# A change to a kernel

A Trainium2 kernel in raw Bass. Each change is traced through the code before it is run; then its result is given, and at the end why.

## The inputs

From the reference program:

~~~python
kernel_name = 'mk_vit_tower_postln_d2_tok_img1024_r4_d89858'
~~~

The reference program's inputs, by name, type and shape:

~~~text
x: float32 [16, 96, 96, 3]
L0_tok_W_proj: float32 [256, 768]
L0_tok_b_proj: float32 [256]
L0_tok_pos_emb: float32 [36, 256]
L0_attn_Wk: float32 [256, 256]
L0_attn_Wq: float32 [256, 256]
L0_attn_Wv: float32 [256, 256]
L0_attn_Wu: float32 [256, 256]
L0_attn_kln_w: float32 [16]
L0_attn_kln_b: float32 [16]
L0_attn_qln_w: float32 [16]
L0_attn_qln_b: float32 [16]
L0_ffn_cn_w1: float32 [256, 256]
L0_ffn_cn_b1: float32 [256]
L0_ffn_cn_w2: float32 [256, 128]
L0_ffn_cn_b2: float32 [128]
L0_ffn_cn_w3: float32 [128, 64]
L0_ffn_cn_b3: float32 [64]
L0_ffn_cn_w4: float32 [64, 1]
L0_ffn_cn_b4: float32 [1]
L0_ffn_gc_w1: float32 [256, 128]
L0_ffn_gc_b1: float32 [128]
L0_ffn_gc_w2: float32 [128, 64]
L0_ffn_gc_b2: float32 [64]
L0_ffn_gc_w3: float32 [64, 1]
L0_ffn_gc_b3: float32 [1]
L0_ffn_adaptive_range: float32 [1]
L1_attn_Wq: float32 [256, 256]
L1_attn_bq: float32 [256]
L1_attn_Wk: float32 [256, 256]
L1_attn_bk: float32 [256]
L1_attn_Wv: float32 [256, 256]
L1_attn_bv: float32 [256]
L1_attn_Wo: float32 [256, 256]
L1_attn_bo: float32 [256]
L1_ffn_Wr: float32 [256, 64]
L1_ffn_br: float32 [64]
L1_ffn_Wup: float32 [64, 256, 64]
L1_ffn_bup: float32 [64, 64]
L1_ffn_Wgate: float32 [64, 256, 64]
L1_ffn_bgate: float32 [64, 64]
L1_ffn_Wdown: float32 [64, 64, 256]
L1_ffn_bdown: float32 [64, 256]
~~~

## The kernel

This version passes the check below. Parts that the changes do not touch are left out, as marked.

~~~python
from contextlib import ExitStack
import numpy as np
import concourse.bass as bass
from concourse import mybir
F32 = mybir.dt.float32
F32R = mybir.dt.float32r
ALU = mybir.AluOpType
ACT = mybir.ActivationFunctionType
AX = mybir.AxisListType
P = 128
B, SEQ, E = 16, 36, 256
NT = B * SEQ
HALF = NT // 2
EC = E // P
KD = 768 // P
HEADS, HD = 16, 16
HPC = P // HD
QP = 64
QT = NT // 4
POOL_HEADS = (2,0)
DVE_HEADS = 5
PAIRS = B // 2
TRI = 3
NTRI = 6
TT, TTN = 96, 6
NX, XH = 64, 64
XP = NX // 2
GROUP = 64
NG = NT // GROUP
NGH = (NG + 1) // 2
BUDGET = NG * 16
EPS = 1e-5
NEG = -1e30
CYCLES = 3
WU = 2 * XP
WS = 4
HS = 4
HEAD = 1
LAG = 2
AHEAD = 3
TURN = {"scores": 6, "shift": 40, "sums": 48, "groups": 51, "selected": 65, "counts": 74, "total": 98}
FB = 3
FP = 2
CST = {}
# ... lines 45 to 47 left out
    def put(name, a):
        nonlocal at
        full = np.zeros((P, a.shape[1]), np.float32)
        full[:a.shape[0]] = a
        CST[name] = (at, a.shape[1])
        parts.append(full)
        at += a.shape[1]
# ... lines 55 to 75 left out
    half = HD // 2
# ... lines 77 to 82 left out
CONST = _constants()
PAR = ["kln_w", "kln_b", "qln_w", "qln_b", "b_proj", "b_proj1", "cn_b1", "cn_b11", "cn_b2", "cn_b3", "cn_b4",
       "gc_b1", "gc_b2", "gc_b3", "ar", "bq", "bq1", "bk", "bk1", "bv", "bv1", "bo", "bo1"]
PCOL = {n: i for i, n in enumerate(PAR)}
NPAR = len(PAR)
SHUFFLE = [p - 8 if p % 16 >= 8 else p + 8 for p in range(32)]
def build(nc, d, out):
    ctx = ExitStack()
    with ctx:
        def sb(name, shape, dt=F32):
            return ctx.enter_context(nc.sbuf_tensor(name, shape, dt))
        def sem(name):
            return ctx.enter_context(nc.semaphore(name))
        ps = ctx.enter_context(nc.psum_tensor("ps", [P, 8, 512], F32))
# ... lines 97 to 105 left out
        w_in = into[:, 4 * EC * E:].rearrange("p (u c n) -> p u c n", c=EC, n=P)
# ... lines 107 to 109 left out
        wr = sb("wr", [P, EC, NX])
# ... lines 111 to 114 left out
        wdown = sb("wdown", [P, XP, E])
        ha = sb("ha", [P, EC, NT])
# ... lines 117 to 120 left out
        kc = res
        def part(area, at, *shape, rows=P):
            n = int(np.prod(shape))
            flat = area[0:rows, at:at + n]
            if len(shape) == 1:
                return flat
            axes = "abcd"[:len(shape)]
            return flat.rearrange(f"p ({' '.join(axes)}) -> p {' '.join(axes)}",
                                  **{x: k for x, k in zip(axes[1:], shape[1:])})
# ... lines 130 to 132 left out
        kb = part(big, 0, EC, HPC, NT)
# ... lines 134 to 138 left out
        scal = sb("scal", [P, 2, HPC])
# ... lines 140 to 161 left out
        lg = part(tmp, 0, TTN, NX, rows=TT)
# ... lines 163 to 192 left out
        fs_dram = nc.dram_tensor("fs_dram", (NX, NT), F32, kind="Internal").ap()
# ... lines 194 to 199 left out
        before = xc[:].rearrange("p c n -> p (c n)")[:, 0:2 * NT - NX]
        parts = nc.alloc_sbuf_tensor_at("parts", [P, 2 * EC * NT + WS * 2 * E], F32R, offset=big_at + 4 * 2 * nk * HALF)
        x_hi = parts[:, 0:EC * NT].rearrange("p (c n) -> p c n", c=EC)
        x_lo = parts[:, EC * NT:2 * EC * NT].rearrange("p (c n) -> p c n", c=EC)
        w_parts = parts[:, 2 * EC * NT:].rearrange("p (s part n) -> p s part n", s=WS, part=2)
# ... lines 205 to 209 left out
        def C(name, rows=P):
            a, n = CST[name]
            return cst[0:rows, a:a + n]
        def par_col(name, rows=P):
            return par[0:rows, PCOL[name]:PCOL[name] + 1]
# ... lines 215 to 225 left out
        s_ld_in = sem("s_ld_in")
        s_ld_down = sem("s_ld_down")
# ... lines 228 to 246 left out
        s_kb2_ready = sem("s_kb2_ready")
# ... lines 248 to 250 left out
        s_khat_ready = sem("s_khat_ready")
# ... lines 252 to 254 left out
        s_scal_ready = sem("s_scal_ready")
# ... lines 256 to 274 left out
        s_var_psum = sem("s_var_psum")
        s_sdn_ready = sem("s_sdn_ready")
        s_x_ready = sem("s_x_ready")
# ... lines 278 to 295 left out
        s_lg_psum = sem("s_lg_psum")
# ... lines 297 to 316 left out
        s_ug_psum = sem("s_ug_psum")
        s_ug_ready = sem("s_ug_ready")
        s_hh_ready = sem("s_hh_ready")
        s_xhi_ready = sem("s_xhi_ready")
        s_xlo_ready = sem("s_xlo_ready")
        s_whi_ready = sem("s_whi_ready")
        s_wlo_ready = sem("s_wlo_ready")
# ... lines 324 to 326 left out
        s_y_psum = sem("s_y_psum")
# ... lines 328 to 338 left out
        def hs_(half):
            return slice(half * HALF, (half + 1) * HALF)
        def split(ap):
            return ap.rearrange("p (b t) -> p b t", t=SEQ)
        @block.sync
        def _(sp):
# ... lines 345 to 361 left out
            sp.dma_start(into[:, 4 * EC * E:], d["w_in"]).then_inc(s_ld_in, 16)
            sp.dma_start(wdown[:], d["wdown"]).then_inc(s_ld_down, 16)
            sp.wait_ge(s_u_psum, 2)
            sp.dma_start(wa1[:], d["wa1"]).then_inc(s_ld_a1, 16)
# ... lines 366 to 377 left out
            for i in range(TTN):
                sp.wait_ge(s_out_ready, i + 1)
                sp.dma_start(out[i * TT:(i + 1) * TT, :], ofin[:, i, :]).then_inc(s_stored, 16)
            sp.wait_ge(s_stored, 16 * TTN)
        cw1 = cw[:, 0:2 * E].rearrange("p (c n) -> p c n", c=EC)
        cw2 = cw[:, 2 * E:2 * E + 2 * P].rearrange("p (c n) -> p c n", c=EC)
# ... lines 384 to 388 left out
        def layer_in(layer):
            return ha if layer == 0 else hb
        def outputs_of(i):
            if i == PAIRS:
                return ((PAIRS - 2, 3 * P), (PAIRS - 1, 0))
            return ((i - 2, 3 * P),) if i >= 2 else ()
        def values_of(layer):
            return hb if layer == 0 else ha
        def pass_io(cy):
            return [(hb, res), (res, xc), (xc, res)][cy]
        @block.tensor
        def _(pe):
            def proj(w, x, bank, half_first=True):
                for half in range(2):
                    for c in range(EC):
                        for k in range(EC):
                            ins = pe.matmul(ps[:, bank + 2 * c + half, 0:HALF], w[:, k, c * P:(c + 1) * P],
                                            x[:, k, hs_(half)], start=(k == 0), stop=(k == EC - 1))
                return ins
# ... lines 408 to 424 left out
            def mean(n, half):
                pe.wait_ge(s_r_ready, 2 * n + half + 1)
                for c in range(EC):
                    ins = pe.matmul(ps[:, 6 + half, 0:HALF], C("all_mean"), res[:, c, hs_(half)],
                                    start=(c == 0), stop=(c == EC - 1))
                ins.then_inc(s_mean_psum, 1)
            def variance(n, half):
                pe.wait_ge(s_sqn_ready, 2 * n + half + 1)
                for c in range(EC):
                    ins = pe.matmul(ps[:, 3 * half, 0:HALF], C("all_mean"), sq[:, c, hs_(half)],
                                    start=(c == 0), stop=(c == EC - 1))
                ins.then_inc(s_var_psum, 1)
            def attention(layer):
                x = layer_in(layer)
                w = wa0 if layer == 0 else wa1
                def project_values(half):
                    if layer == 0:
                        pe.wait_ge(s_ld_a0v, 16)
                        pe.wait_ge(s_khat_ready if half else s_kcopy, 2 if half else 1)
                    else:
                        pe.wait_ge(s_qb_ready, 2 * half + 2)
                    for c in range(EC):
                        for k in range(EC):
                            ins = pe.matmul(ps[:, 2 + c if layer == 0 else 4 + half + 2 * c, 0:HALF],
                                            w[:, 2, k, c * P:(c + 1) * P], x[:, k, hs_(half)],
                                            start=(k == 0), stop=(k == EC - 1))
                    ins.then_inc(s_vt_psum, 1)
                def back(m):
                    pe.wait_ge(s_hrs_ready, m + 1)
                    pe.wait_ge(s_vt_ready, 1)
                    for t in (0, 2, 1, 3):
                        if t == 1:
                            pe.wait_ge(s_back_first, 2 * m + 2)
                        for c in range(EC):
                            ins = pe.matmul(ps[:, 4 * m + 2 * (t // 2) + c, (t % 2) * QT:(t % 2 + 1) * QT],
                                            C("head_back")[32 * t:32 * t + 32, c * P:(c + 1) * P],
                                            hrs[32 * t:32 * t + 32, m], start=True, stop=True)
                        ins.then_inc(s_back_psum if t % 2 else s_back_first, 1)
# ... lines 463 to 484 left out
                else:
                    pe.wait_ge(s_ld_a1, 16)
                    for half in range(2):
                        pe.wait_ge(s_x_ready, 3 + half)
                        for m, psum in ((1, s_k1_psum), (0, s_q1_psum)):
                            for c in range(EC):
                                for k in range(EC):
                                    ins = pe.matmul(ps[:, 4 * (1 - m) + 2 * c + half, 0:HALF],
                                                    wa1[:, m, k, c * P:(c + 1) * P], x[:, k, hs_(half)],
                                                    start=(k == 0), stop=(k == EC - 1))
                            ins.then_inc(psum, 1)
                    for half in range(2):
                        project_values(half)
                def scores(n, i):
                    if i == PAIRS // 2 - 1:
                        pe.wait_ge(s_q_ready, 2 * layer + 2)
                    if i == PAIRS // 2:
                        pe.wait_ge(s_kb2_ready, 2 + layer)
                    if i == 1 and layer == 0:
                        pe.wait_ge(s_vt_ready, 2)
                    if i >= 2:
                        pe.wait_ge(s_s_read if layer == 0 else s_sub_ready, n - 1)
                    for j in range(2):
                        b = 2 * i + j
                        for c in range(EC):
                            ins = pe.matmul(ps[QP * j:QP * j + QP, 2 * (i % 2) + c, 0:HPC * SEQ],
                                            qt[:, c, b * SEQ:b * SEQ + QP], kb[:, c, :, b * SEQ:(b + 1) * SEQ],
                                            start=True, stop=True)
                    ins.then_inc(s_s_psum, 1)
                def values(n, i):
                    if i == 0:
                        pe.wait_ge(s_qhat_ready if layer == 0 else s_qb_ready, 2 + 2 * layer)
                    if n:
                        pe.wait_ge(s_vm_ready, n)
                    for j in range(2):
                        pe.wait_ge(s_xr_ready, 2 * n + j + 1)
                        for c in range(EC):
                            ins = pe.transpose(ps[0:TRI * SEQ, 6, j * E + c * P:j * E + c * P + P], xr[:, j, c, :], ident)
                    ins.then_inc(s_v_psum, 1)
# ... lines 524 to 541 left out
                def weigh(n):
                    pe.wait_ge(s_pt_ready, n + 1)
                    pe.wait_ge(s_vm_ready, n + 1)
                    if n:
                        pe.wait_ge(s_o_ready, n)
                    for j in range(2):
                        for t in range(NTRI):
                            a, b_ = TRI * HD * t, min(TRI * HD * (t + 1), E)
                            ins = pe.matmul(ps[QP * j:QP * j + QP, 7, a:b_], pt[:, n % 2, t, QP * j:QP * j + QP],
                                            vm[:, n % 2, j, a:b_], start=True, stop=True)
                    ins.then_inc(s_o_psum, 1)
                def project_out(half):
                    for c in range(EC):
                        for k in range(EC):
                            ins = pe.matmul(ps[:, 2 * half + c, 0:HALF], w[:, 3, k, c * P:(c + 1) * P],
                                            cx[:, k, hs_(half)], start=(k == 0), stop=(k == EC - 1))
                    ins.then_inc(s_u_psum, 1)
# ... lines 559 to 583 left out
            def global_net(layer):
                if layer == 1:
                    pe.wait_ge(s_ld_gc, 16)
                    pe.wait_ge(s_gsum_ready, 1)
                    pe.wait_ge(s_l1r, 1)
                    for k in range(EC):
                        ins = pe.matmul(ps[:, 1, 320:320 + B], gw1[:, k, :], gsum[:, k, :],
                                        start=(k == 0), stop=(k == EC - 1))
                    ins.then_inc(s_g1p, 1)
                elif layer == 2:
                    pe.wait_ge(s_g1r, 1)
                    pe.matmul(ps[0:64, 1, 336:336 + B], gw2, gg1[:], start=True, stop=True).then_inc(s_g2p, 1)
                else:
                    pe.wait_ge(s_g2r, 1)
                    pe.matmul(ps[:, 1, 352:352 + B], gw3, gg2[:], start=True, stop=True).then_inc(s_g3p, 1)
            pe.wait_ge(s_ld_cn, 16)
            for cy in range(CYCLES):
                xin, _ = pass_io(cy)
                for half in range(2):
                    u = 2 * cy + half
                    if cy == 0:
                        pe.wait_ge(s_x_ready, half + 1)
                    else:
                        pe.wait_ge(s_f_ready, u - 1)
# ... lines 608 to 637 left out
            def route(step):
                if step == "scores":
                    pe.wait_ge(s_sc_ready, 1)
                    for i in range(TTN // 2):
                        ins = pe.transpose(ps[:, 3, i * TT:(i + 1) * TT],
                                           sc[:, i, :, :].rearrange("p h e -> p (h e)"), ident[0:TT, 0:TT])
                    ins.then_inc(s_tr_psum, 1)
                elif step == "shift":
                    pe.wait_ge(s_srt_ready, 1)
                    pe.matmul(ps[0:NX, 2, 0:HALF], ident[:, NX:P], srt[:], start=True, stop=True).then_inc(s_sh_psum, 1)
                elif step == "sums":
                    pe.wait_ge(s_st_ready, 1)
                    pe.matmul(ps[:, 1, 0:2 * NG], both, st[:], start=True, stop=True).then_inc(s_st_psum, 1)
                elif step == "groups":
                    pe.wait_ge(s_dg_ready, 1)
                    for j, bank in enumerate((0, 2)):
                        pe.matmul(ps[:, bank, 0:HALF], C("ones", NX),
                                  dg[:].rearrange("p g e -> p (g e)")[:, hs_(j)], start=True, stop=True)\
                          .then_inc(s_g_psum, 1)
                elif step == "selected":
                    pe.wait_ge(s_d_ready, 2)
                    pe.matmul(ps[:, 1, 0:NG], C("same_expert"), sel[:], start=True, stop=True).then_inc(s_d_psum, 1)
                elif step == "counts":
                    pe.wait_ge(s_cnt_ready, nk)
                    pe.matmul(ps[0:NX, 2, 0:nk], C("same_expert")[:, 0:NX], cnt[:, 0:nk], start=True, stop=True)
                    pe.matmul(ps[NX:P, 2, 0:nk], C("same_expert")[:, NX:P], cnt[:, 0:nk], start=True, stop=False)
                    pe.matmul(ps[NX:P, 2, 0:nk], ident[0:NX, 0:NX], cnt[0:NX, nk:2 * nk], start=False, stop=True)\
                      .then_inc(s_cnt_psum, 1)
                elif step == "total":
                    pe.wait_ge(s_mk_ready, 1)
                    pe.matmul(ps[:, 3, 0:HALF], C("same_half"), msc[:], start=True, stop=True).then_inc(s_sum_psum, 1)
            pe.wait_ge(s_ld_wr, 32)
            pe.wait_ge(s_x_ready, 6)
            for i in range(TTN):
                for k in range(EC):
                    ins = pe.matmul(ps[0:TT, 3, i * NX:(i + 1) * NX], ha[:, k, i * TT:(i + 1) * TT], wr[:, k, :],
                                    start=(k == 0), stop=(k == EC - 1))
            ins.then_inc(s_lg_psum, 1)
            pe.wait_ge(s_xhi_ready, 1)
            pe.wait_ge(s_xlo_ready, 1)
            for u in range(WU):
                pe.wait_ge(s_whi_ready, u + 1)
                pe.wait_ge(s_wlo_ready, u + 1)
                if u >= 2:
                    pe.wait_ge(s_ug_ready, u - 1)
                for half in range(2):
                    for step, at in TURN.items():
                        if at == 2 * u + half:
                            route(step)
                    for k in range(EC):
                        for w_part, x_part in ((0, x_hi), (0, x_lo), (1, x_hi)):
                            ins = pe.matmul(ps[:, 4 + 2 * (u % 2) + half, 0:HALF],
                                            w_parts[:, u % WS, w_part, k * P:(k + 1) * P], x_part[:, k, hs_(half)],
                                            start=(k == 0 and w_part == 0 and x_part is x_hi),
                                            stop=(k == EC - 1 and w_part == 1))
                ins.then_inc(s_ug_psum, 1)
            for step, at in TURN.items():
                if at >= 2 * WU:
                    route(step)
            pe.wait_ge(s_fs_ready, 1)
            for p in range(XP):
                pe.wait_ge(s_whi_ready, WU + p + 1)
                pe.wait_ge(s_wlo_ready, WU + p + 1)
                pe.wait_ge(s_hhi_ready, p + 1)
                pe.wait_ge(s_hlo_ready, p + 1)
                for half in range(2):
                    for c in range(EC):
                        for w_part, h_part in ((0, 0), (0, 1), (1, 0)):
                            ins = pe.matmul(ps[:, 2 * c + half, 0:HALF],
                                            w_parts[:, (WU + p) % WS, w_part, c * P:(c + 1) * P],
                                            h_parts[:, p % HS, h_part, hs_(half)],
                                            start=(p == 0 and w_part == 0 and h_part == 0), stop=False)
                ins.then_inc(s_y_psum, 1)
            pe.wait_ge(s_ld_misc, 48)
            for half in range(2):
                for c in range(EC):
                    ins = pe.matmul(ps[:, 2 * c + half, 0:HALF], bdown[NX * half:NX * half + NX, c * P:(c + 1) * P],
                                    fst[NX * half:NX * half + NX, :], start=False, stop=True)
            ins.then_inc(s_y_psum, 1)
            pe.wait_ge(s_y_ready, 1)
            for i in range(TTN):
# ... lines 719 to 724 left out
        def _(act):
            act.preload_act_table(ACT.Sqrt)
            act.memzero(qt[:, :, NT:NT + QP]).then_inc(s_act_n, 1)
            for m in range(2):
                act.wait_ge(s_w_psum, m + 1)
                act.activation(wkc[:, m].rearrange("p c n -> p (c n)"), ps[:, 4 + m, :], ACT.Copy)\
                   .then_inc(s_w_ready, 1)
            def bank4(first, half=None):
                return ps[:, first:first + 4, 0:HALF].rearrange("p (c h) n -> p c h n", c=EC)
            def halves(x):
                return x[:, :, 0:NT].rearrange("p c (h n) -> p c h n", h=2)
            def square(n, half):
                act.wait_ge(s_xc_ready, 2 * n + half + 1)
                act.activation(sq[:, :, hs_(half)], xc[:, :, hs_(half)], ACT.Square).then_inc(s_sqn_ready, 1)
            def deviation(n, half):
                act.wait_ge(s_var_psum, 2 * n + half + 1)
                act.activation(sd[:, 0, hs_(half)], ps[:, 3 * half, 0:HALF], ACT.Sqrt, bias=C("eps"))\
                   .then_inc(s_sdn_ready, 1)
            def attention(layer):
                def spread_keys(half, first, last):
                    for h in range(first, last):
                        for c in range(EC):
                            if layer == 0:
                                ins = act.activation(kb[:, c, h, hs_(half)], kc[:, c, hs_(half)], ACT.Identity,
                                                     bias=scal[:, 1, h:h + 1], scale=scal[:, 0, h:h + 1])
                            else:
                                ins = act.activation(kb[:, c, h, hs_(half)], kc[:, c, hs_(half)], ACT.Copy,
                                                     scale=C("head_of")[:, h:h + 1])
                    return ins
                if layer == 0:
                    act.wait_ge(s_ld_par, 16)
                    act.wait_ge(s_ld_cst, 16)
                    act.wait_ge(s_kcopy, 1)
                    act.activation(sq, kc[:], ACT.Square).then_inc(s_sq_k, 1)
                    act.wait_ge(s_kcopy, 2)
                    act.activation(sd, cx[:], ACT.Square).then_inc(s_sq_q, 1)
                    for m, psum in enumerate((s_kvar, s_qvar)):
                        act.wait_ge(psum, 1)
                        act.activation(hsd[:, m], ps[:, 4 * m, 0:QT], ACT.Sqrt, bias=C("eps")).then_inc(s_hsd_ready, 1)
                    act.wait_ge(s_scal_ready, 1)
                    act.wait_ge(s_khat_ready, 1)
                    spread_keys(0, DVE_HEADS, HPC).then_inc(s_kb_ready, 1)
                    for half in range(2):
                        act.wait_ge(s_qhat_ready, half + 1)
                        act.activation(qt[:, :, hs_(half)], cx[:, :, hs_(half)], ACT.Identity, bias=par_col("qln_b"),
                                       scale=par_col("qln_w")).then_inc(s_q_ready, 1)
                else:
                    for half in range(2):
                        for m, (psum, bias, buf) in enumerate(((s_k1_psum, "bk", kc), (s_q1_psum, "bq", cx))):
# ... lines 774 to 777 left out
                            ins.then_inc(s_qb_ready, 1)
                    act.wait_ge(s_khat_ready, 3)
                    spread_keys(0, DVE_HEADS, HPC).then_inc(s_kb_ready, 1)
                n0 = PAIRS * layer
                def exps(n):
                    act.wait_ge(s_sub_ready, n + 1)
                    if n >= 2:
                        act.wait_ge(s_turn_psum, n - 1 + layer)
                        act.wait_ge(s_rs_done, n - 1)
                    act.activation(psb[:, n % 2, 0:HEADS, :], ssb[:, n % 2], ACT.Exp, scale=0.25)\
                       .then_inc(s_p_ready, 1)
# ... lines 789 to 807 left out
                def keep_values(n):
                    act.wait_ge(s_v_psum, n + 1)
                    if n >= 2:
                        act.wait_ge(s_o_psum, n - 1)
                    act.activation(vm[:, n % 2].rearrange("p j e -> p (j e)"), ps[0:TRI * SEQ, 6, :], ACT.Copy)\
                       .then_inc(s_vm_ready, 1)
                for i in range(PAIRS + 2):
                    if i >= 1:
                        keep_turned(i - 1)
                    if i == layer:
                        act.wait_ge(s_khat_ready, 2 * layer + 2)
                    if layer <= i < 3:
                        mine = HPC - POOL_HEADS[layer]
                        steps = 3 - layer
                        ins = spread_keys(1, mine * (i - layer) // steps, mine * (i - layer + 1) // steps)
                        if i == 2:
                            ins.then_inc(s_kb2_ready, 1)
                    if i < PAIRS:
                        exps(n0 + i)
                        keep_values(n0 + i)
                act.preload_act_table(ACT.Sqrt)
                for half in range(2):
                    square(2 * layer, half)
                    deviation(2 * layer, half)
            attention(0)
            def global_net(layer):
                if layer == 1:
                    act.wait_ge(s_g1p, 1)
                    act.activation(gg1[:], ps[:, 1, 320:320 + B], ACT.Gelu, bias=par_col("gc_b1"), scale=1.0 / SEQ)\
                       .then_inc(s_g1r, 1)
                elif layer == 2:
                    act.wait_ge(s_g2p, 1)
                    act.activation(gg2[:], ps[0:64, 1, 336:336 + B], ACT.Gelu, bias=par_col("gc_b2", 64))\
                       .then_inc(s_g2r, 1)
                else:
                    act.wait_ge(s_g3p, 1)
                    act.wait_ge(s_pool_ready, 1)
                    act.activation(gth[:], ps[:, 1, 352:352 + B], ACT.Tanh, bias=gco[:, 1:2], scale=0.5)\
                       .then_inc(s_g3r, 1)
# ... lines 847 to 866 left out
                    act.wait_ge(s_l4p, 2 * cy + half + 1)
                    act.activation(th[:, hs_(half)], ps[:, 4 * half, 0:HALF], ACT.Tanh, bias=gco[:, 0:1], scale=0.5)\
                       .then_inc(s_th_ready, 1)
            act.preload_act_table(ACT.Sqrt)
            for half in range(2):
                square(1, half)
            for half in range(2):
                deviation(1, half)
            attention(1)
            act.wait_ge(s_x_ready, 6)
            act.activation(x_hi, ha[:], ACT.Copy).then_inc(s_xhi_ready, 1)
            def split_weights(u):
                if u >= WS:
                    if u - WS < WU:
                        act.wait_ge(s_ug_psum, u - WS + 1)
                    else:
                        act.wait_ge(s_y_psum, u - WS - WU + 1)
                w_ = w_in[:, u].rearrange("p c n -> p (c n)") if u < WU else wdown[:, u - WU]
                act.activation(w_parts[:, u % WS, 0], w_, ACT.Copy).then_inc(s_whi_ready, 1)
            act.wait_ge(s_ld_in, 16)
            act.wait_ge(s_ld_down, 16)
            act.wait_ge(s_ld_misc, 48)
            for u in range(AHEAD):
                split_weights(u)
            act.wait_ge(s_lg_sub, 1)
            act.activation(sc[:].rearrange("p i h e -> p h i e"), lg[:].rearrange("p (h i) e -> p h i e", h=2),
                           ACT.Exp).then_inc(s_lg_exp, 1)
            def split_hidden(p):
                act.wait_ge(s_hw_ready, p + 1)
                if p >= HS:
                    act.wait_ge(s_y_psum, p - HS + 1)
                act.activation(h_parts[:, p % HS, 0], hw[p % 3], ACT.Copy).then_inc(s_hhi_ready, 1)
            for u in range(WU):
                split_weights(u + AHEAD)
                p = u // 2
                if u == WU - 2:
                    for q in range(HEAD):
                        split_hidden(q)
                act.wait_ge(s_ug_psum, u + 1)
                if p >= 2:
                    act.wait_ge(s_hh_ready, p - 1)
# ... lines 908 to 919 left out
            act.preload_act_table(ACT.Sqrt)
            act.wait_ge(s_ag_ready, TTN)
            act.activation(sdf[:], ag[:, :, 1], ACT.Sqrt, bias=C("eps", TT)).then_inc(s_sdn_ready, 1)
        @block.gpsimd
        def _(pool):
            for j in range(2):
                pool.memset(psb[:, j, HEADS:NTRI * TRI, :], 0.0).then_inc(s_pool_n, 1)
            pool.wait_ge(s_ld_cst, 16)
            for layer in range(2):
                vt = values_of(layer)
                for i in range(PAIRS):
                    if i == 1 and POOL_HEADS[layer]:
                        pool.wait_ge(s_khat_ready, 2 * layer + 2)
                        pool.wait_ge(s_scal_ready, 1)
                        for h in range(HPC - POOL_HEADS[layer], HPC):
                            for c in range(EC):
                                ins = pool.tensor_scalar(kb[:, c, h, hs_(1)], kc[:, c, hs_(1)], scal[:, 0, h:h + 1],
                                                         scal[:, 1, h:h + 1], ALU.mult, ALU.add)
                        ins.then_inc(s_kb2_ready, 1)
                    if layer and i == 1:
                        def blocks(x, half):
                            return x[:, :, hs_(half)].rearrange("p c (b t) -> p c b t", t=SEQ)
                        cosb = C("cos").unsqueeze(1).unsqueeze(1).to_broadcast([P, EC, B // 2, SEQ])
                        sinb = C("sin").unsqueeze(1).unsqueeze(1).to_broadcast([P, EC, B // 2, SEQ])
                        pool.wait_ge(s_qswap_ready, 1)
                        pool.tensor_tensor(blocks(xc, 0), blocks(xc, 0), sinb, ALU.mult).then_inc(s_rope_n, 1)
                        pool.tensor_tensor(blocks(cx, 1), blocks(cx, 1), cosb, ALU.mult).then_inc(s_rope_n, 1)
                        pool.wait_ge(s_rope_n, 2)
                        pool.tensor_tensor(qt[:, :, hs_(1)], cx[:, :, hs_(1)], xc[:, :, hs_(0)], ALU.add)\
                            .then_inc(s_q_ready, 1)
                    if layer or i:
                        pool.wait_ge(s_v_psum, PAIRS * layer + i)
                    pool.wait_ge(s_vt_ready, 2 * layer + 1 + i // (PAIRS // 2))
                    for j in range(2):
                        b = 2 * i + j
                        rep = vt[:, :, b * SEQ:(b + 1) * SEQ].unsqueeze(2).to_broadcast([P, EC, TRI, SEQ])
                        own = C("v_mask").rearrange("p (k r) -> p k r", r=TRI).unsqueeze(3).to_broadcast([P, EC, TRI, SEQ])
                        pool.tensor_tensor(xr[:, j].rearrange("p k (r t) -> p k r t", r=TRI), rep, own, ALU.mult)\
                            .then_inc(s_xr_ready, 1)
            pool.wait_ge(s_ld_cst, 16)
            pool.wait_ge(s_x_ready, 6)
            pool.memset(sel[:], 0.0).then_inc(s_pool_n, 1)
            for i, (rows, first) in enumerate(((slice(0, NX), 0), (slice(NX, P), NG - NGH))):
                at = NT - NX + NX * first
                pool.wait_ge(s_pool_n, 3 + 3 * i)
                pool.memset(before[rows, 0:at], 1.0).then_inc(s_pool_n, 1)
                pool.tensor_copy(before[rows, at:at + NX], C("before")[rows, :]).then_inc(s_pool_n, 1)
                pool.memset(before[rows, at + NX:2 * NT - NX], 0.0).then_inc(s_pool_n, 1)
            pool.wait_ge(s_pool_n, 9)
            def split_weights(u):
                pool.wait_ge(s_whi_ready, u + 1)
                w_ = w_in[:, u].rearrange("p c n -> p (c n)") if u < WU else wdown[:, u - WU]
                pool.tensor_tensor(w_parts[:, u % WS, 1], w_, w_parts[:, u % WS, 0].bitcast(F32), ALU.subtract)\
                    .then_inc(s_wlo_ready, 1)
            for u in range(AHEAD):
                split_weights(u)
            for u in range(WU):
                split_weights(u + AHEAD)
                if u % 2:
                    p = u // 2
                    pool.wait_ge(s_ug_ready, u + 1)
                    pool.tensor_tensor(hh[:, p], uu[:, p % 2], vv[:, p % 2], ALU.mult).then_inc(s_hh_ready, 1)
            for p in range(XP - AHEAD):
                split_weights(WU + p + AHEAD)
        @block.vector
        def _(v):
            marked = [0]
            def mark(ins):
                marked[0] += 1
                return ins.then_inc(s_dve_n, 1)
            def chain(ins):
                mark(ins)
                v.wait_ge(s_dve_n, marked[0])
# ... lines 993 to 995 left out
            chain(v.tensor_scalar(gco[:, 0:1], par_col("cn_b4"), 0.5, None, ALU.mult))
            v.tensor_scalar(gco[:, 1:2], par_col("gc_b3"), 0.5, None, ALU.mult).then_inc(s_pool_ready, 1)
            for c in range(EC):
                mark(v.tensor_scalar(posb[:, c], posb[:, c], par_col("b_proj1" if c else "b_proj"), None, ALU.add))
# ... lines 1000 to 1006 left out
            def halves(x):
                return x[:, :, 0:NT].rearrange("p c (h n) -> p c h n", h=2)
            def center(n, half):
                v.wait_ge(s_mean_psum, 2 * n + half + 1)
                v.wait_ge(s_r_ready, 2 * n + half + 1)
                v.tensor_tensor(xc[:, :, hs_(half)], res[:, :, hs_(half)],
                                ps[:, 6 + half, 0:HALF].unsqueeze(1).to_broadcast([P, EC, HALF]), ALU.subtract)\
                 .then_inc(s_xc_ready, 1)
            def rescale(n, half, dst):
                v.wait_ge(s_sdn_ready, 2 * n + half + 1)
                chain(v.reciprocal(rs[:, 0, hs_(half)], sd[:, 0, hs_(half)]))
                v.wait_ge(s_xc_ready, 2 * n + half + 1)
                v.tensor_tensor(dst[:, :, hs_(half)], xc[:, :, hs_(half)],
                                rs[:, 0, hs_(half)].unsqueeze(1).to_broadcast([P, EC, HALF]), ALU.mult)\
                 .then_inc(s_x_ready, 1)
            def attention(layer):
                def keep_values_t(half):
                    v.wait_ge(s_vt_psum, 2 * layer + half + 1)
                    for c in range(EC):
                        ins = v.tensor_copy(values_of(layer)[:, c, hs_(half)],
                                            ps[:, 2 + c if layer == 0 else 4 + half + 2 * c, 0:HALF])
                    ins.then_inc(s_vt_ready, 1)
                if layer == 0:
                    v.wait_ge(s_ld_cst, 16)
                    for j, col in enumerate(("kln_w", "kln_b")):
                        ins = v.tensor_scalar(scal[:, j], C("head_of"), par_col(col), None, ALU.mult)
                    ins.then_inc(s_scal_ready, 1)
                    v.wait_ge(s_kraw, 1)
                    for c in range(EC):
# ... lines 1036 to 1049 left out
                    for m, (x_, done) in enumerate(((kc, s_khat_ready), (cx, s_qhat_ready))):
# ... lines 1051 to 1054 left out
                        if m == 0:
                            v.wait_ge(s_scal_ready, 1)
                            v.wait_ge(s_khat_ready, 1)
                            for h in range(DVE_HEADS):
                                for c in range(EC):
# ... lines 1060 to 1062 left out
                    def second_half():
                        keep_values_t(1)
                else:
                    cosb = C("cos").unsqueeze(1).unsqueeze(1).to_broadcast([P, EC, B // 2, SEQ])
                    sinb = C("sin").unsqueeze(1).unsqueeze(1).to_broadcast([P, EC, B // 2, SEQ])
                    def blocks(x, half):
                        return x[:, :, hs_(half)].rearrange("p c (b t) -> p c b t", t=SEQ)
# ... lines 1070 to 1080 left out
                    v.tensor_tensor(kc[:, :, hs_(0)], kc[:, :, hs_(0)], xc[:, :, hs_(0)], ALU.add)\
                     .then_inc(s_khat_ready, 1)
                    v.wait_ge(s_dve_n, marked[0])
                    v.tensor_tensor(qt[:, :, hs_(0)], cx[:, :, hs_(0)], sq[:, :, hs_(0)], ALU.add)\
                     .then_inc(s_q_ready, 1)
                    keep_values_t(0)
                    v.wait_ge(s_khat_ready, 3)
                    v.wait_ge(s_qb_ready, 4)
                    v.stream_shuffle(xc[:, :, hs_(0)], cx[:, :, hs_(1)], SHUFFLE).then_inc(s_qswap_ready, 1)
# ... lines 1090 to 1094 left out
                    def second_half():
                        v.wait_ge(s_qb_ready, 4)
                        mark(v.stream_shuffle(xc[:, :, hs_(1)], kc[:, :, hs_(1)], SHUFFLE))
                        v.wait_ge(s_dve_n, marked[0])
                        mark(v.tensor_tensor(blocks(xc, 1), blocks(xc, 1), sinb, ALU.mult))
                        chain(v.tensor_tensor(blocks(kc, 1), blocks(kc, 1), cosb, ALU.mult))
                        v.tensor_tensor(kc[:, :, hs_(1)], kc[:, :, hs_(1)], xc[:, :, hs_(1)], ALU.add)\
                         .then_inc(s_khat_ready, 1)
                n0 = PAIRS * layer
                def spread(a):
                    return a.unsqueeze(2).to_broadcast([P, HEADS, SEQ])
                def shift(n, i):
# ... lines 1107 to 1118 left out
                    if layer == 0:
                        v.wait_ge(s_s_read, n + 1)
                        chain(v.tensor_reduce(mx[:, a], ssb[:, a], AX.X, ALU.max))
                        v.tensor_tensor(ssb[:, a], ssb[:, a], spread(mx[:, a]), ALU.subtract).then_inc(s_sub_ready, 1)
                    else:
                        v.wait_ge(s_dve_n, marked[0])
                        v.tensor_tensor(sh, pss, mv.unsqueeze(3).to_broadcast([P, EC, HPC, SEQ]), ALU.subtract)\
                         .then_inc(s_sub_ready, 1)
                def sums(n):
                    a = n % 2
                    v.wait_ge(s_p_ready, n + 1)
                    v.tensor_reduce(sm[:, a], psb[:, a, 0:HEADS, :], AX.X, ALU.add).then_inc(s_rs_done, 1)
                    v.wait_ge(s_rs_done, n + 1)
                    chain(v.reciprocal(rc[:, a], sm[:, a]))
                def keep_weighed(n):
                    a = n % 2
                    v.wait_ge(s_o_psum, n + 1)
                    if n >= 2:
                        v.wait_ge(s_turn_psum, n + layer + 1)
                    v.tensor_tensor(osb[:, a].rearrange("p (h d) -> p h d", d=HD),
                                    ps[:, 7, 0:E].rearrange("p (h d) -> p h d", d=HD),
                                    rc[:, a].unsqueeze(2).to_broadcast([P, HEADS, HD]), ALU.mult)\
                     .then_inc(s_o_ready, 1)
                def residual(half):
                    x = layer_in(layer)
                    v.wait_ge(s_u_psum, 2 * layer + half + 1)
                    for c in range(EC):
                        if layer == 0:
                            ins = v.tensor_tensor(res[:, c, hs_(half)], ps[:, 2 * half + c, 0:HALF], x[:, c, hs_(half)],
                                                  ALU.add)
                        else:
                            ins = v.scalar_tensor_tensor(res[:, c, hs_(half)], ps[:, 2 * half + c, 0:HALF],
                                                         par_col("bo1" if c else "bo"), x[:, c, hs_(half)],
                                                         ALU.add, ALU.add)
                    ins.then_inc(s_r_ready, 1)
# ... lines 1154 to 1174 left out
            attention(0)
            v.wait_ge(s_x_ready, 2)
            for c in range(EC):
                ins = v.tensor_reduce(gsum[:, c], split(hb[:, c, :]), AX.X, ALU.add)
# ... lines 1179 to 1197 left out
                    ins.then_inc(s_f_ready, 1)
                    if cy == CYCLES - 1:
                        v.wait_ge(s_f_ready, u + 1)
                        v.tensor_tensor(res[:, :, t_], res[:, :, t_], hb[:, :, t_], ALU.add).then_inc(s_r_ready, 1)
            for half in range(2):
                center(1, half)
            for half in range(2):
                rescale(1, half, hb)
            attention(1)
            v.wait_ge(s_xhi_ready, 1)
            v.tensor_tensor(x_lo, ha[:], x_hi.bitcast(F32), ALU.subtract).then_inc(s_xlo_ready, 1)
            v.wait_ge(s_lg_psum, 1)
            v.wait_ge(s_ld_wr, 32)
            chain(v.tensor_tensor(lg[:], ps[0:TT, 3, 0:TTN * NX].rearrange("p (i e) -> p i e", e=NX),
                                  br[:].unsqueeze(1).to_broadcast([TT, TTN, NX]), ALU.add))
            chain(v.tensor_reduce(lm[:], lg[:], AX.X, ALU.max))
            v.tensor_tensor(lg[:], lg[:], lm[:].unsqueeze(2).to_broadcast([TT, TTN, NX]), ALU.subtract)\
             .then_inc(s_lg_sub, 1)
            v.wait_ge(s_lg_exp, 1)
            chain(v.tensor_reduce(ls[:].rearrange("p (i h) -> p i h", h=2), sc[:], AX.X, ALU.add))
            chain(v.reciprocal(lr[:], ls[:]))
            flat = sc[:].rearrange("p i h e -> p (i h) e")
            v.tensor_tensor(flat, flat, lr[:].unsqueeze(2).to_broadcast([TT, TTN, NX]), ALU.mult)\
# ... lines 1221 to 1297 left out
            chain(v.tensor_tensor(rank[:, 0:NGH], rank[:, 0:NGH], rank[:, NGH:2 * NGH], ALU.add))
            v.tensor_scalar(sel[0:NX, 0:NGH], rank[0:NX, 0:NGH], float(BUDGET), None, ALU.is_lt).then_inc(s_d_ready, 1)
            v.tensor_scalar(sel[NX:P, NGH:NG], rank[NX:P, 2 * NGH - NG:NGH], float(BUDGET), None, ALU.is_lt)\
             .then_inc(s_d_ready, 1)
# ... lines 1302 to 1337 left out
            for p in range(XP + LAG):
# ... lines 1339 to 1344 left out
                if p >= LAG:
                    q = p - LAG
                    v.wait_ge(s_hhi_ready, q + 1)
                    v.tensor_tensor(h_parts[:, q % HS, 1], hw[q % 3], h_parts[:, q % HS, 0].bitcast(F32), ALU.subtract)\
                     .then_inc(s_hlo_ready, 1)
            v.wait_ge(s_y_psum, XP + 1)
            for c in range(EC):
                ins = v.tensor_tensor(res[:, c].rearrange("p (h n) -> p h n", h=2), ps[:, 2 * c:2 * c + 2, 0:HALF],
# ... lines 1353 to 1363 left out
def _layout(a):
    def chunks(w):
        return np.ascontiguousarray(w.reshape(-1, P, w.shape[1]).transpose(1, 0, 2))
    x = a["x"].reshape(B, 6, 16, 6, 16, 3).transpose(2, 4, 5, 0, 1, 3).reshape(768, NT)
    cols = {
        "kln_w": np.tile(a["L0_attn_kln_w"], HPC), "kln_b": np.tile(a["L0_attn_kln_b"], HPC),
        "qln_w": np.tile(a["L0_attn_qln_w"], HPC), "qln_b": np.tile(a["L0_attn_qln_b"], HPC),
        "b_proj": a["L0_tok_b_proj"], "cn_b1": a["L0_ffn_cn_b1"], "cn_b2": a["L0_ffn_cn_b2"],
        "cn_b3": a["L0_ffn_cn_b3"], "cn_b4": np.tile(a["L0_ffn_cn_b4"], P), "gc_b1": a["L0_ffn_gc_b1"],
        "gc_b2": a["L0_ffn_gc_b2"], "gc_b3": np.tile(a["L0_ffn_gc_b3"], P), "ar": np.tile(a["L0_ffn_adaptive_range"], P),
# ... lines 1374 to 1380 left out
    def top(w, rows=P):
        full = np.zeros((rows, w.shape[1]), np.float32)
        full[:w.shape[0]] = w
        return full
    cw = np.concatenate([chunks(a["L0_ffn_cn_w1"]).reshape(P, -1), chunks(a["L0_ffn_cn_w2"]).reshape(P, -1),
                         a["L0_ffn_cn_w3"], top(np.tile(a["L0_ffn_cn_w4"], (1, P)))], axis=1)
    gw = np.concatenate([chunks(a["L0_ffn_gc_w1"]).reshape(P, -1), a["L0_ffn_gc_w2"],
                         top(np.tile(a["L0_ffn_gc_w3"], (1, P)))], axis=1)
    def experts_in(w):
        return w.reshape(XP, 2, EC, P, XH).transpose(3, 0, 2, 1, 4).reshape(P, XP, E)
    return {
# ... lines 1392 to 1396 left out
        "cw": cw, "gw": gw, "wr": chunks(a["L1_ffn_Wr"]), "br": np.tile(a["L1_ffn_br"][None, :], (TT, 1)),
        "bdown": np.tile(a["L1_ffn_bdown"], (2, 1)), "bup": a["L1_ffn_bup"].reshape(XP, P).T,
# ... lines 1399 to 1402 left out
def kernel(**inputs):
    import concourse.bacc as _bacc
    from concourse.bass_utils import run_bass_kernel_spmd as _run
    arrays = {k: np.ascontiguousarray(v) for k, v in _layout({k: np.asarray(v) for k, v in inputs.items()}).items()}
    nc = _bacc.Bacc("TRN2", target_bir_lowering=False, num_devices=1)
    d = {k: nc.dram_tensor(k + "_in", v.shape, F32, kind="ExternalInput").ap() for k, v in arrays.items()}
    out = nc.dram_tensor("out", (NT, E), F32, kind="ExternalOutput").ap()
    build(nc, d, out)
    r = _run(nc, [{k + "_in": v for k, v in arrays.items()}], core_ids=[0])
    return r.results[0]["out"].reshape(B, SEQ, E)
~~~

## The check

Each version is built for the chip and then run in the instruction-level simulator with its race detector on. The run must end, and the outputs must be finite and agree with the reference within bounds. A version can fail by a data race, a semaphore race, a deadlock, NaN or inf, wrong values, a read of memory that it has not written, or a refusal by the build. The simulator fills memory that was never written with NaN and refuses most reads of bytes that still belong to an earlier tile.

## Change 1, to the kernel above

~~~diff
--- before.py
+++ after.py
@@ -17,7 +17,7 @@
 HPC = P // HD
 QP = 64
 QT = NT // 4
-POOL_HEADS = (2,0)
+POOL_HEADS = (3, 2)
 DVE_HEADS = 5
 PAIRS = B // 2
 TRI = 3
@@ -499,7 +499,7 @@
                     if i == PAIRS // 2 - 1:
                         pe.wait_ge(s_q_ready, 2 * layer + 2)
                     if i == PAIRS // 2:
-                        pe.wait_ge(s_kb2_ready, 2 + layer)
+                        pe.wait_ge(s_kb2_ready, 2 + 2 * layer)
                     if i == 1 and layer == 0:
                         pe.wait_ge(s_vt_ready, 2)
                     if i >= 2:
@@ -666,21 +666,26 @@
                 elif step == "total":
                     pe.wait_ge(s_mk_ready, 1)
                     pe.matmul(ps[:, 3, 0:HALF], C("same_half"), msc[:], start=True, stop=True).then_inc(s_sum_psum, 1)
+            def logits(half):
+                pe.wait_ge(s_x_ready, 5 + half)
+                for i in range(half * TTN // 2, (half + 1) * TTN // 2):
+                    for k in range(EC):
+                        ins = pe.matmul(ps[0:TT, 3, i * NX:(i + 1) * NX], ha[:, k, i * TT:(i + 1) * TT], wr[:, k, :],
+                                        start=(k == 0), stop=(k == EC - 1))
+                ins.then_inc(s_lg_psum, 1)
             pe.wait_ge(s_ld_wr, 32)
-            pe.wait_ge(s_x_ready, 6)
-            for i in range(TTN):
-                for k in range(EC):
-                    ins = pe.matmul(ps[0:TT, 3, i * NX:(i + 1) * NX], ha[:, k, i * TT:(i + 1) * TT], wr[:, k, :],
-                                    start=(k == 0), stop=(k == EC - 1))
-            ins.then_inc(s_lg_psum, 1)
-            pe.wait_ge(s_xhi_ready, 1)
-            pe.wait_ge(s_xlo_ready, 1)
+            logits(0)
             for u in range(WU):
                 pe.wait_ge(s_whi_ready, u + 1)
                 pe.wait_ge(s_wlo_ready, u + 1)
                 if u >= 2:
                     pe.wait_ge(s_ug_ready, u - 1)
                 for half in range(2):
+                    if u == 0:
+                        if half:
+                            logits(1)
+                        pe.wait_ge(s_xhi_ready, half + 1)
+                        pe.wait_ge(s_xlo_ready, half + 1)
                     for step, at in TURN.items():
                         if at == 2 * u + half:
                             route(step)
@@ -740,6 +745,14 @@
                 act.wait_ge(s_var_psum, 2 * n + half + 1)
                 act.activation(sd[:, 0, hs_(half)], ps[:, 3 * half, 0:HALF], ACT.Sqrt, bias=C("eps"))\
                    .then_inc(s_sdn_ready, 1)
+            def split_weights(u):
+                if u >= WS:
+                    if u - WS < WU:
+                        act.wait_ge(s_ug_psum, u - WS + 1)
+                    else:
+                        act.wait_ge(s_y_psum, u - WS - WU + 1)
+                w_ = w_in[:, u].rearrange("p c n -> p (c n)") if u < WU else wdown[:, u - WU]
+                act.activation(w_parts[:, u % WS, 0], w_, ACT.Copy).then_inc(s_whi_ready, 1)
             def attention(layer):
                 def spread_keys(half, first, last):
                     for h in range(first, last):
@@ -828,6 +841,11 @@
                 act.preload_act_table(ACT.Sqrt)
                 for half in range(2):
                     square(2 * layer, half)
+                    if layer == 1 and half == 0:
+                        act.wait_ge(s_ld_in, 16)
+                        act.wait_ge(s_ld_down, 16)
+                        for u in range(AHEAD):
+                            split_weights(u)
                     deviation(2 * layer, half)
             attention(0)
             def global_net(layer):
@@ -873,21 +891,10 @@
             for half in range(2):
                 deviation(1, half)
             attention(1)
-            act.wait_ge(s_x_ready, 6)
-            act.activation(x_hi, ha[:], ACT.Copy).then_inc(s_xhi_ready, 1)
-            def split_weights(u):
-                if u >= WS:
-                    if u - WS < WU:
-                        act.wait_ge(s_ug_psum, u - WS + 1)
-                    else:
-                        act.wait_ge(s_y_psum, u - WS - WU + 1)
-                w_ = w_in[:, u].rearrange("p c n -> p (c n)") if u < WU else wdown[:, u - WU]
-                act.activation(w_parts[:, u % WS, 0], w_, ACT.Copy).then_inc(s_whi_ready, 1)
-            act.wait_ge(s_ld_in, 16)
-            act.wait_ge(s_ld_down, 16)
+            for half in range(2):
+                act.wait_ge(s_x_ready, 5 + half)
+                act.activation(x_hi[:, :, hs_(half)], ha[:, :, hs_(half)], ACT.Copy).then_inc(s_xhi_ready, 1)
             act.wait_ge(s_ld_misc, 48)
-            for u in range(AHEAD):
-                split_weights(u)
             act.wait_ge(s_lg_sub, 1)
             act.activation(sc[:].rearrange("p i h e -> p h i e"), lg[:].rearrange("p (h i) e -> p h i e", h=2),
                            ACT.Exp).then_inc(s_lg_exp, 1)
@@ -928,14 +935,6 @@
             for layer in range(2):
                 vt = values_of(layer)
                 for i in range(PAIRS):
-                    if i == 1 and POOL_HEADS[layer]:
-                        pool.wait_ge(s_khat_ready, 2 * layer + 2)
-                        pool.wait_ge(s_scal_ready, 1)
-                        for h in range(HPC - POOL_HEADS[layer], HPC):
-                            for c in range(EC):
-                                ins = pool.tensor_scalar(kb[:, c, h, hs_(1)], kc[:, c, hs_(1)], scal[:, 0, h:h + 1],
-                                                         scal[:, 1, h:h + 1], ALU.mult, ALU.add)
-                        ins.then_inc(s_kb2_ready, 1)
                     if layer and i == 1:
                         def blocks(x, half):
                             return x[:, :, hs_(half)].rearrange("p c (b t) -> p c b t", t=SEQ)
@@ -947,6 +946,17 @@
                         pool.wait_ge(s_rope_n, 2)
                         pool.tensor_tensor(qt[:, :, hs_(1)], cx[:, :, hs_(1)], xc[:, :, hs_(0)], ALU.add)\
                             .then_inc(s_q_ready, 1)
+                    if i == 1 + layer and POOL_HEADS[layer]:
+                        pool.wait_ge(s_khat_ready, 2 * layer + 2)
+                        for h in range(HPC - POOL_HEADS[layer], HPC):
+                            for c in range(EC):
+                                if layer == 0:
+                                    ins = pool.tensor_scalar(kb[:, c, h, hs_(1)], kc[:, c, hs_(1)], scal[:, 0, h:h + 1],
+                                                             scal[:, 1, h:h + 1], ALU.mult, ALU.add)
+                                else:
+                                    ins = pool.tensor_scalar(kb[:, c, h, hs_(1)], kc[:, c, hs_(1)],
+                                                             C("head_of")[:, h:h + 1], None, ALU.mult)
+                        ins.then_inc(s_kb2_ready, 1)
                     if layer or i:
                         pool.wait_ge(s_v_psum, PAIRS * layer + i)
                     pool.wait_ge(s_vt_ready, 2 * layer + 1 + i // (PAIRS // 2))
@@ -957,6 +967,16 @@
                         pool.tensor_tensor(xr[:, j].rearrange("p k (r t) -> p k r t", r=TRI), rep, own, ALU.mult)\
                             .then_inc(s_xr_ready, 1)
             pool.wait_ge(s_ld_cst, 16)
+            def split_weights(u):
+                pool.wait_ge(s_whi_ready, u + 1)
+                w_ = w_in[:, u].rearrange("p c n -> p (c n)") if u < WU else wdown[:, u - WU]
+                pool.tensor_tensor(w_parts[:, u % WS, 1], w_, w_parts[:, u % WS, 0].bitcast(F32), ALU.subtract)\
+                    .then_inc(s_wlo_ready, 1)
+            for u in range(AHEAD):
+                split_weights(u)
+            pool.wait_ge(s_xhi_ready, 1)
+            pool.tensor_tensor(x_lo[:, :, hs_(0)], ha[:, :, hs_(0)], x_hi[:, :, hs_(0)].bitcast(F32), ALU.subtract)\
+                .then_inc(s_xlo_ready, 1)
             pool.wait_ge(s_x_ready, 6)
             pool.memset(sel[:], 0.0).then_inc(s_pool_n, 1)
             for i, (rows, first) in enumerate(((slice(0, NX), 0), (slice(NX, P), NG - NGH))):
@@ -966,13 +986,6 @@
                 pool.tensor_copy(before[rows, at:at + NX], C("before")[rows, :]).then_inc(s_pool_n, 1)
                 pool.memset(before[rows, at + NX:2 * NT - NX], 0.0).then_inc(s_pool_n, 1)
             pool.wait_ge(s_pool_n, 9)
-            def split_weights(u):
-                pool.wait_ge(s_whi_ready, u + 1)
-                w_ = w_in[:, u].rearrange("p c n -> p (c n)") if u < WU else wdown[:, u - WU]
-                pool.tensor_tensor(w_parts[:, u % WS, 1], w_, w_parts[:, u % WS, 0].bitcast(F32), ALU.subtract)\
-                    .then_inc(s_wlo_ready, 1)
-            for u in range(AHEAD):
-                split_weights(u)
             for u in range(WU):
                 split_weights(u + AHEAD)
                 if u % 2:
@@ -1204,9 +1217,11 @@
             for half in range(2):
                 rescale(1, half, hb)
             attention(1)
-            v.wait_ge(s_xhi_ready, 1)
-            v.tensor_tensor(x_lo, ha[:], x_hi.bitcast(F32), ALU.subtract).then_inc(s_xlo_ready, 1)
-            v.wait_ge(s_lg_psum, 1)
+            v.wait_ge(s_xhi_ready, 2)
+            v.wait_ge(s_xlo_ready, 1)
+            v.tensor_tensor(x_lo[:, :, hs_(1)], ha[:, :, hs_(1)], x_hi[:, :, hs_(1)].bitcast(F32), ALU.subtract)\
+             .then_inc(s_xlo_ready, 1)
+            v.wait_ge(s_lg_psum, 2)
             v.wait_ge(s_ld_wr, 32)
             chain(v.tensor_tensor(lg[:], ps[0:TT, 3, 0:TTN * NX].rearrange("p (i e) -> p i e", e=NX),
                                   br[:].unsqueeze(1).to_broadcast([TT, TTN, NX]), ALU.add))
~~~

### Trace

1. The diff, hunk by hunk.
 - `POOL_HEADS` goes from (2,0) to (3,2), which moves kb half-1 heads between ACT and Pool.
 - In `scores`, the `s_kb2_ready` target becomes 2 + 2*layer.
 - PE: the router logits (bank 3, ha, wr) split into `logits(0)` and `logits(1)`; the x_hi/x_lo waits become per half; `s_lg_psum` now reaches 2.
 - ACT: `split_weights` is defined earlier. Its first three trips move between `square(2,0)` and `deviation(2,0)`, and x_hi is written in halves.
 - Pool: kb spreading moves to i == 1 + layer, with a `head_of` branch, and loses the `s_scal_ready` wait. The first three w_lo and x_lo half 0 move ahead of the `before` fill.
 - DVE: x_lo half 1 only; waits on `s_xhi_ready` 2, `s_xlo_ready` 1 and `s_lg_psum` 2.

2. Head cover. Layer 0: mine = 8-3 = 5 and steps = 3, so ACT takes 0:1, 1:3, 3:5 and Pool takes 5..7. Layer 1: mine = 6 and steps = 2, at i = 1 and 2, so ACT takes 0:3, 3:6 and Pool takes 6, 7. All eight heads are written once.

3. `s_kb2_ready`. Layer 0 has one increment from ACT (i == 2) and one from Pool, total 2, and PE waits 2. Layer 1 adds two, total 4, and PE waits 2+2*1 = 4. Can a layer-1 increment satisfy the layer-0 wait? Layer-1 spreading waits for `s_khat_ready` 4, far behind layer 0's scores. The counts require every increment, so the wait has one meaning.

4. Could the Pool move deadlock? In layer 1 at i = 2 Pool waits `s_khat_ready` 4, which DVE's `second_half` supplies from `s_qb_ready` 4. ACT already waits for the same value at i == 1, and PE needs Pool's heads only at i = 4. Pool's rope (i = 1) still precedes, and PE needs its `s_q_ready` at i = 3. The printed lines show no cycle; the call site of `second_half` is left out.

5. The removed `s_scal_ready` wait. Pool reads `scal` after `s_khat_ready` 2. In DVE the block for m == 0 contains `v.wait_ge(s_scal_ready, 1)`. If the second khat increment comes after that block, the order is carried through DVE. The lines with the khat increments are left out, so this stays a small open risk.

6. The early w_hi writes. `parts` lies over `big`, where kb lies as well. ACT reaches `square(2,0)` after `exps(15)`, which waits `s_sub_ready` 16, so DVE has read the last scores and PE has finished reading kb. `s_ld_in` and `s_ld_down` are waited before the first trip. Trips 0, 1, 2 use slots 0, 1, 2 of WS = 4, with no reuse wait needed. Which other views sit in that area (sq and sd are views whose areas are left out) cannot be settled here. ACT's later `split_weights(u + 3)` calls run u+3 = 3 onwards, so `s_whi_ready` keeps its sequence. Pool does the same for w_lo.

7. x_hi and x_lo halves. `s_x_ready` runs: `rescale(0)` gives 1, 2; `rescale(1)` gives 3, 4; the last normalization gives 5, 6. ACT writes x_hi half 0 after 5 and half 1 after 6. Pool writes x_lo half 0 after xhi 1. DVE waits xhi 2 and xlo 1 before its own half, so the two increments of `s_xlo_ready` are ordered. PE waits half+1 of each. These waits close. Pool still waits `s_x_ready` 6 before writing `before` over xc.

8. PE `logits(0)`. It waits only for `s_ld_wr` 32 and `pe.wait_ge(s_x_ready, 5 + half)` = 5, then writes `ps[0:TT, 3, i * NX:(i + 1) * NX]` for i = 0..2: bank 3, partitions 0..95, columns 0..191. Who used bank 3 last? `variance(n, half)` writes `ps[:, 3 * half, 0:HALF]`. For n = 2, half = 1 that is bank 3, columns 0..287. Its reader is ACT's `deviation(2, 1)`: `act.activation(sd[:, 0, hs_(half)], ps[:, 3 * half, 0:HALF], ACT.Sqrt, ...)`. The same columns are concerned.

9. Does `s_x_ready` 5 imply that this read is done? The fifth increment comes from `rescale(2, 0, ...)`, which waits `s_sdn_ready` 2*2+0+1 = 5, the increment of `deviation(2, 0)`, reading bank 0. `deviation(2, 1)` gives 6, awaited by `rescale(2, 1)`, which gives `s_x_ready` 6. The removed `pe.wait_ge(s_x_ready, 6)` was the printed chain that covered bank 3: deviation(2,1), sdn 6, rescale(2,1), x_ready 6.

10. Timing. ACT runs `square(2,0)`, three splits, `deviation(2,0)`, `square(2,1)`, `deviation(2,1)`. PE issues `variance(2,1)` after `s_sqn_ready` 6, and the matmul increments `s_var_psum` to 6. ACT starts its bank 3 read on that value. Meanwhile DVE can have finished `rescale(2,0)`, or finish it about then, because it depends only on `deviation(2,0)`. With x_ready at 5, PE writes bank 3 while ACT reads it. Were `rescale(2,0)` late, the read might finish first, but nothing printed demands it. PE queue order covers `variance(2,1)` before `logits(0)`, both being PE writes, but says nothing of ACT's read.

11. Could another wait on that path help? wr's load and `s_x_ready` 5 do not involve `deviation(2,1)`. The tail of PE's attention and the tail of DVE's attention are left out; only an extra wait there for sdn 6 before x_ready 5 would order it, and no printed `rescale(n, 0)` has that. Per the Trainium skill's PSUM page, a TensorE write and a ScalarE read in the same bank and quadrant at the same time are a collision, and a semaphore must guard the bank. Here even the addresses coincide, so if the write lands first, sd half 1 also takes logits for variance.

12. Remaining PE places. u = 0, half 0 writes bank 4, and `logits(1)` follows in bank 3 with x_ready 6. Its columns 192..383 are disjoint from the first half, and each output finishes its k pair before the next start, so no open accumulation is cleared. u = 0, half 1 writes bank 5. Banks 6 and 7 are touched at u = 1, after x_ready 6, so DVE's mean reads are over. DVE's read of lg waits `s_lg_psum` 2, matching the two increments.

13. Ranking. The unordered pair in bank 3, `logits(0)` against `deviation(2, 1)`, is the definite finding. It needs no special value and is met at the end of attention(1). The scal wait and the aliasing of the early w_hi writes rest on unseen lines and rank below. The forecast is a data race on PSUM bank 3, with wrong values only as a consequence.

Verdict before the run: it fails with a data race (chance of passing: 8 in 100).

### Result

The version failed with a data race.

~~~text
PsumBankConflict: PSUM bank conflict (core 0): PE WRITE(ps) and the earlier Activation READ(ps) both use PSUM bank 3, partitions 0-31, and nothing orders them: the earlier instruction is Activation instruction #179 and engine PE is only synchronized with Activation instructions through #178.
Prior Instruction I-2931 : ACT Activation wait:S[s_var_psum]>=6 out=[dt.float32@tmp_set+1440:[[4224, 128], [1, 288]]] in=[dt.float32@ps_set+1536:[[4096, 128], [1, 288]], dt.float32@cst_set+1140:[[1277, 128], [1, 1]], 1, 0] func=ActivationFunctionType.Sqrt  update:S[s_sdn_ready]++1
Current Instruction I-1055 :  PE Matmult wait:S[s_x_ready]>=5 out=[dt.float32@ps_set+1536:[[4096, 96], [1, 64]]] in=[dt.float32@wr_set:[[128, 128], [1, 64]], dt.float32@ha_set:[[1152, 128], [1, 96]]] start_tensor_calc=True stop_tensor_calc=False tile_size=(128, 128) tile_position=(0, 0) 
~~~

## Trying a fix

Steps 8 to 10 found it: ACT instruction #179, waiting `s_var_psum` 6, is `deviation(2, 1)` reading bank 3; the Matmult waiting `s_x_ready` 5 is `logits(0)`. A repair can make that PE write await the read's own increment, `s_sdn_ready` 6.

~~~diff
--- before.py
+++ after.py
@@ -675,4 +675,5 @@
                 ins.then_inc(s_lg_psum, 1)
             pe.wait_ge(s_ld_wr, 32)
+            pe.wait_ge(s_sdn_ready, 6)
             logits(0)
             for u in range(WU):
~~~

Each `deviation` call increments `s_sdn_ready` once, so 6 marks completion of `deviation(2, 1)`; the seventh increment comes later on the same engine. The old `s_x_ready` 6 wait already required this event, so no new deadlock should arise, and the split halves remain. The remaining risk is hidden by the first stop: early `w_parts` writes over memory whose views are left out, or the removed `s_scal_ready` wait. Neither looks broken in printed lines. Chance of passing: 80 in 100.

The patched version passed the check.

The pass confirms that `s_sdn_ready` 6 orders the bank 3 read before `logits(0)`; the patched version was not run on a chip. The patch cures the fault. It gives up the overlap of `logits(0)` with `deviation(2, 1)`, yet `logits(0)` may still start before `rescale(2, 1)` finishes, and the other splits stay. The forecast's doubts about left-out views and the dropped `s_scal_ready` wait brought no failure in the check.

## Why change 1 failed

The deciding rule is in the Trainium skill's PSUM page: accesses by two engines to one bank and quadrant need a semaphore between them. Before the change, the `s_x_ready` 6 wait carried that order through `rescale(2, 1)`. On a chip an overlap raises a collision and can give wrong data. Here the columns coincide too, so harm is possible there (not run).

The trace in hindsight. Steps 8 and 9 decided it, with the right pair of instructions and the right counts.
Step 10, "it depends only on `deviation(2,0)`", is loose but harmless: `rescale(2, 0)` also waits `s_xc_ready` 5 from `center(2, 0)`, which `deviation(2, 0)` already implies through `square(2, 0)` and `variance(2, 0)`.
Step 11, "only an extra wait there for sdn 6 before x_ready 5 would order it", is too narrow: a wait for `s_x_ready` 6 in PE's left-out tail would order the pair as well, since `rescale(2, 1)` waits for `s_sdn_ready` 6.
Steps 4, 5, 6 and 11 rested partly on left-out lines. The doubts about the dropped `s_scal_ready` wait and the early `w_parts` writes concern lines that stand unchanged in the patched version, so the check found no fault in them; step 11's doubt was settled by the message.

To carry over. When a wait is lowered so that half of a PSUM write can start early, check the other engines' last accesses to the destination bank as well as the producer of the operand: the dropped count may have been what ordered them.
